# A change to a kernel

A Trainium2 kernel in Tile for eight cores. Each change is traced through the code before it is run; then its result is given, and at the end why.

## The reference

~~~python
import numpy as np
import jax
import jax.numpy as jnp
def _softmax(x, axis=-1):
    return jax.nn.softmax(x, axis=axis)
def _gelu(x):
    return jax.nn.gelu(x, approximate=True)
def _silu(x):
    return jax.nn.silu(x)
def _sigmoid(x):
    return jax.nn.sigmoid(x)
def _layernorm(x, axis=-1, eps=1e-05):
    m = jnp.mean(x, axis=axis, keepdims=True)
    v = jnp.var(x, axis=axis, keepdims=True)
    return (x - m) / jnp.sqrt(v + eps)
def _scatter_add(tgt, idx, src, axis=0):
    return tgt.at[idx].add(src)
def _segment_sum(src, seg, n):
    return jax.ops.segment_sum(src, seg, n)
kernel_name = 'mk_flamingo_gated_d1_seqx_r8_808dc8'
def setup_float32(seed: int=0):
    np.random.seed(seed)
    _w = jnp.asarray
    def _rec_inputs():
        import jax
        import jax.numpy as jnp
        _rk = jax.random.key(0)
        x = 7.22e-05 + 1 * jax.random.normal(jax.random.fold_in(_rk, 1), (2, 512, 128), jnp.float32)
        _lenS = 512 - jax.random.randint(jax.random.fold_in(_rk, 7), (2,), 0, max(1, 512 // 4) + 1, jnp.int32)
        _lenS2 = 32 - jax.random.randint(jax.random.fold_in(_rk, 8), (2,), 0, max(1, 32 // 4) + 1, jnp.int32)
        _ctx_1024P = jax.random.normal(jax.random.fold_in(_rk, 11), (2, 16, 128), jnp.float32)
        _ctx_1024c = jax.random.dirichlet(jax.random.fold_in(_rk, 511), 0.3 * jnp.ones((16,), jnp.float32), (2, 32))
        _ctx_1024t = jnp.einsum('bsk,bkd->bsd', _ctx_1024c, _ctx_1024P)
        _ctx_1024t = _ctx_1024t * jax.lax.rsqrt(jnp.mean(jnp.square(_ctx_1024t)) + 1e-12) * 0.953939
        ctx_1024 = 4.13588e-05 + 0.999923 * (_ctx_1024t + 0.3 * jax.random.normal(jax.random.fold_in(_rk, 611), (2, 32, 128), jnp.float32))
        _g = jax.random.normal(jax.random.fold_in(_rk, 9001), (2, 1), jnp.float32)
        _g = jnp.sign(_g) * jnp.maximum(jnp.abs(_g), 1.0) + (_g == 0) * 1.0
        g_xattn = _g[0]
        g_ffn = _g[1]
        return (x, ctx_1024, g_xattn, g_ffn)
    x, ctx_1024, g_xattn, g_ffn = _rec_inputs()
    def _L0_xattn_setup():
        import jax, jax.numpy as jnp
        import numpy as np
        EMBED = 128
        HEADS = 16
        HEAD_DIM = EMBED // HEADS
        key = jax.random.key(0)
        ks = jax.random.split(key, 10)
        B, N, M = (4, 256, 256)
        s = 1.0 / np.sqrt(EMBED)
        return {'xq': jax.random.normal(ks[0], (B, N, EMBED), jnp.float32), 'xk': jax.random.normal(ks[1], (B, M, EMBED), jnp.float32), 'xv': jax.random.normal(ks[2], (B, M, EMBED), jnp.float32), 'Wq': jax.random.normal(ks[3], (EMBED, EMBED), jnp.float32) * s, 'bq': jnp.zeros((EMBED,), jnp.float32), 'Wk': jax.random.normal(ks[4], (EMBED, EMBED), jnp.float32) * s, 'bk': jnp.zeros((EMBED,), jnp.float32), 'Wv': jax.random.normal(ks[5], (EMBED, EMBED), jnp.float32) * s, 'bv': jnp.zeros((EMBED,), jnp.float32), 'Wo': jax.random.normal(ks[6], (EMBED, EMBED), jnp.float32) * s}
    _L0_xattn_all = _L0_xattn_setup()
    _L0_xattn_in = {k: v for k, v in _L0_xattn_all.items() if k in ('Wq', 'bq', 'Wk', 'bk', 'Wv', 'bv', 'Wo')}
    del _L0_xattn_all
    def _L0_ffn_setup():
        import jax, jax.numpy as jnp
        import numpy as np
        HIDDEN = 128
        INTER = 512
        N_EXPERTS = 8
        TOP_K = 2
        INIT_STD = 0.02
        key = jax.random.key(0)
        ks = jax.random.split(key, 6)
        x = jax.random.normal(ks[0], (2, 128, HIDDEN), dtype=jnp.float32)
        Wg = jax.random.normal(ks[1], (N_EXPERTS, HIDDEN), dtype=jnp.float32) * INIT_STD
        W1 = jax.random.normal(ks[2], (N_EXPERTS, HIDDEN, INTER), dtype=jnp.float32) * INIT_STD
        b1 = jnp.zeros((N_EXPERTS, INTER), dtype=jnp.float32)
        W2 = jax.random.normal(ks[3], (N_EXPERTS, INTER, HIDDEN), dtype=jnp.float32) * INIT_STD
        b2 = jnp.zeros((N_EXPERTS, HIDDEN), dtype=jnp.float32)
        return {'x': x, 'Wg': Wg, 'W1': W1, 'b1': b1, 'W2': W2, 'b2': b2}
    _L0_ffn_all = _L0_ffn_setup()
    _L0_ffn_in = {k: v for k, v in _L0_ffn_all.items() if k in ('Wg', 'W1', 'b1', 'W2', 'b2')}
    del _L0_ffn_all
    return {'x': x, 'ctx_1024': ctx_1024, 'g_xattn': g_xattn, 'g_ffn': g_ffn, 'L0_xattn_Wq': _L0_xattn_in['Wq'], 'L0_xattn_bq': _L0_xattn_in['bq'], 'L0_xattn_Wk': _L0_xattn_in['Wk'], 'L0_xattn_bk': _L0_xattn_in['bk'], 'L0_xattn_Wv': _L0_xattn_in['Wv'], 'L0_xattn_bv': _L0_xattn_in['bv'], 'L0_xattn_Wo': _L0_xattn_in['Wo'], 'L0_ffn_Wg': _L0_ffn_in['Wg'], 'L0_ffn_W1': _L0_ffn_in['W1'], 'L0_ffn_b1': _L0_ffn_in['b1'], 'L0_ffn_W2': _L0_ffn_in['W2'], 'L0_ffn_b2': _L0_ffn_in['b2']}
def reference_float32(x, ctx_1024, g_xattn, g_ffn, L0_xattn_Wq, L0_xattn_bq, L0_xattn_Wk, L0_xattn_bk, L0_xattn_Wv, L0_xattn_bv, L0_xattn_Wo, L0_ffn_Wg, L0_ffn_W1, L0_ffn_b1, L0_ffn_W2, L0_ffn_b2):
    import jax
    import jax.numpy as jnp
    def _L0_xattn_ref(xq, xk, xv, Wq, bq, Wk, bk, Wv, bv, Wo):
        import jax, jax.numpy as jnp
        import numpy as np
        EMBED = 128
        HEADS = 16
        HEAD_DIM = EMBED // HEADS
        B, N, _ = xq.shape
        M = xk.shape[1]
        scale = HEAD_DIM ** (-0.5)
        q = (xq @ Wq.T + bq).reshape(B, N, HEADS, HEAD_DIM).transpose(0, 2, 1, 3)
        k = (xk @ Wk.T + bk).reshape(B, M, HEADS, HEAD_DIM).transpose(0, 2, 1, 3)
        v = (xv @ Wv.T + bv).reshape(B, M, HEADS, HEAD_DIM).transpose(0, 2, 1, 3)
        scores = jnp.einsum('bhnd,bhmd->bhnm', q, k) * scale
        weights = jax.nn.softmax(scores, axis=-1)
        out = jnp.einsum('bhnm,bhmd->bhnd', weights, v)
        out = out.transpose(0, 2, 1, 3).reshape(B, N, EMBED)
        return out @ Wo.T
    def _L0_ffn_ref(x, Wg, W1, b1, W2, b2):
        import jax, jax.numpy as jnp
        import numpy as np
        HIDDEN = 128
        INTER = 512
        N_EXPERTS = 8
        TOP_K = 2
        INIT_STD = 0.02
        orig_shape = x.shape
        xt = x.reshape(-1, HIDDEN)
        T = xt.shape[0]
        logits = xt @ Wg.T
        topk_logits, topk_idx = jax.lax.top_k(logits, TOP_K)
        w = jax.nn.softmax(topk_logits, axis=-1)
        rows = jnp.arange(T)[:, None]
        gates = jnp.zeros((T, N_EXPERTS), xt.dtype).at[rows, topk_idx].add(w)
        h = jnp.einsum('th,ehi->tei', xt, W1) + b1
        h = jax.nn.gelu(h, approximate=False)
        o = jnp.einsum('tei,eih->teh', h, W2) + b2
        y = jnp.einsum('te,teh->th', gates, o)
        return y.reshape(orig_shape)
    x = x + jnp.tanh(g_xattn[0]) * _L0_xattn_ref(_layernorm(x, axis=-1), ctx_1024, ctx_1024, L0_xattn_Wq, L0_xattn_bq, L0_xattn_Wk, L0_xattn_bk, L0_xattn_Wv, L0_xattn_bv, L0_xattn_Wo)
    x = x + jnp.tanh(g_ffn[0]) * _L0_ffn_ref(_layernorm(x, axis=-1), L0_ffn_Wg, L0_ffn_W1, L0_ffn_b1, L0_ffn_W2, L0_ffn_b2)
    return x
_drawn_inputs = setup_float32
def setup_float32(seed=0):
    import zlib
    import numpy as np
    out = dict(_drawn_inputs(seed))
    spreads = {'L0_xattn_bq': (0.0, 0.347),
     'L0_xattn_bk': (0.0, 0.8),
     'L0_xattn_bv': (0.0, 0.1),
     'L0_ffn_b1': (0.0, 0.562),
     'L0_ffn_b2': (0.0, 0.1)}
    factors = {}
    for name, (base, spread) in spreads.items():
        noise = np.random.default_rng([zlib.crc32(name.encode()), seed]).standard_normal(out[name].shape)
        drawn = base * np.exp(spread * noise) if base else spread * noise
        out[name] = jnp.asarray(drawn.astype(out[name].dtype))
    for name, factor in factors.items():
        out[name] = (out[name] * factor).astype(out[name].dtype)
    return out
def setup_inputs():
    return {k: jnp.asarray(v).astype(jnp.bfloat16) for k, v in setup_float32(0).items()}
def reference(**inputs):
    out = reference_float32(**{k: v.astype(jnp.float32) for k, v in inputs.items()})
    return jax.tree.map(lambda v: v.astype(jnp.bfloat16), out)
~~~

## The kernel

This version passes the check below.

~~~python
import numpy as np
import ml_dtypes
from concourse import mybir
import concourse.bass as bass
BF = mybir.dt.bfloat16
F32 = mybir.dt.float32
U32 = mybir.dt.uint32
ACT = mybir.ActivationFunctionType
ALU = mybir.AluOpType
AX = mybir.AxisListType
ENG = mybir.EngineType
def input_shard_spec():
    return {
        "x": (("core_a",), ("core_b", "hbm"), None),
        "ctx_1024": (("core_a",), None, None),
    }
def kernel(tc, ins, outs):
    with tc.sbuf_pool(name="sb", bufs=1) as sb, tc.psum_pool(name="ps", bufs=1) as ps:
        body(tc, ins, outs, sb, ps)
def body(tc, ins, outs, sb, ps):
    nc = tc.nc
    out = outs[0]
    x, ctx = ins["x"], ins["ctx_1024"]
    Wq, Wk, Wv, Wo = (ins["L0_xattn_" + n] for n in ("Wq", "Wk", "Wv", "Wo"))
    bq, bk, bv = (ins["L0_xattn_" + n] for n in ("bq", "bk", "bv"))
    Wg, W1, b1, W2, b2 = (ins["L0_ffn_" + n] for n in ("Wg", "W1", "b1", "W2", "b2"))
    V, A, P, T, SY = nc.vector, nc.scalar, nc.gpsimd, nc.tensor, nc.sync
    every = [sb.tile([128, 512], BF, name="every%d" % h) for h in range(2)]
    with tc.manual_schedule(engines={ENG.PE, ENG.Activation, ENG.DVE, ENG.Pool, ENG.SP}):
        def S(shape, dt, name):
            return sb.tile(shape, dt, name=name)
        allb = ps.tile([128, 8, 512], F32, name="allb")
        def bank(n, dt, name):
            return allb[:, n] if dt == F32 else allb[:, n].bitcast(dt)
        def mm(o, l, r, start, stop):
            return T.matmul(o, l, r, start=start, stop=stop, skip_group_check=True)
        x_sb = S([128, 128], BF, "x_sb")
        ctx_sb = S([128, 128], BF, "ctx_sb")
        wk_sb, wq_sb, wv_sb, wo_sb = (S([128, 128], BF, n) for n in ("wk_sb", "wq_sb", "wv_sb", "wo_sb"))
        bkc, bvc = (S([128, 1], BF, n) for n in ("bkc", "bvc"))
        bqr = S([128, 128], BF, "bqr")
        gc = S([128, 2], BF, "gc")
        b17 = S([128, 4], BF, "b17")
        BR = S([128, 512], BF, "BR")
        wg_sb = S([128, 128], BF, "wg_sb")
        b2s = S([128, 128], BF, "b2s")
        w1_sb = S([128, 8, 512], BF, "w1_sb")
        w2_sb = S([128, 8, 4, 128], BF, "w2_sb")
        dummy = S([128, 512], BF, "dummy")
        ident = S([128, 128], BF, "ident")
        perm = S([128, 2, 16, 4], BF, "perm")
        mask16 = S([128, 16], BF, "mask16")
        em = S([128, 4, 16], BF, "em")
        eps, one, mhalf = (S([128, 1], F32, n) for n in ("eps", "one", "mhalf"))
        A.preload_act_table_set("natural_log_exp_and_others")
        V.memset(dummy[:], 0.0)
        V.memset(ident[:], 0.0)
        V.memset(perm[:], 0.0)
        V.memset(mask16[:], 1.0)
        V.memset(em[:], 1.0)
        V.memset(eps[:], 1e-5)
        V.memset(one[:], 1.0)
        V.memset(mhalf[:], -0.5)
        V.memset(ctx_sb[32:64, :], 0.0)
        V.memset(ctx_sb[64:128, :], 0.0)
        V.memset(bqr[:], 0.0)
        V.memset(BR[:], 0.0)
        V.memset(wg_sb[:], 0.0)
        V.memset(b2s[:], 0.0)
        SY.dma_start(out=x_sb[:], in_=x[0])
        SY.dma_start(out=wk_sb[:], in_=Wk[:, :])
        SY.dma_start(out=ctx_sb[0:32, :], in_=ctx[0])
        SY.dma_start(out=wq_sb[:], in_=Wq[:, :])
        SY.dma_start(out=bkc[:], in_=bk[:].unsqueeze(1))
        SY.dma_start(out=bqr[0:1, :], in_=bq[:].unsqueeze(0))
        SY.dma_start(out=wv_sb[:], in_=Wv[:, :])
        SY.dma_start(out=gc[:, 0:1], in_=ins["g_xattn"][:].unsqueeze(0).to_broadcast([128, 1]))
        SY.dma_start(out=wo_sb[:], in_=Wo[:, :])
        SY.dma_start(out=wg_sb[0:8, :], in_=Wg[:, :])
        SY.dma_start(out=BR[0:8, :], in_=b1[:, :])
        SY.dma_start(out=gc[:, 1:2], in_=ins["g_ffn"][:].unsqueeze(0).to_broadcast([128, 1]))
        SY.dma_start(out=bvc[:], in_=bv[:].unsqueeze(1))
        def load_w1(e, n=2):
            SY.dma_start(out=w1_sb[:, e:e + n, :], in_=W1[e:e + n].rearrange("e h i -> h e i"))
        def load_w2(e):
            SY.dma_start(out=w2_sb[:, e:e + 2], in_=W2[e:e + 2].rearrange("e (p c) h -> p e c h", c=4))
        load_w1(0)
        SY.dma_start(out=b2s[0:8, :], in_=b2[:, :])
        load_w1(2, 4)
        SY.dma_start(out=b17[:], in_=b1[7].rearrange("(p c) -> p c", c=4))
        load_w2(0)
        load_w1(6)
        load_w2(2)
        load_w2(4)
        load_w2(6)
        P.affine_select(out=ident[:], in_=ident[:], compare_op=ALU.not_equal, fill=1.0, base=0,
                        pattern=[[-1, 128]], channel_multiplier=1)
        P.affine_select(out=perm[:], in_=perm[:], compare_op=ALU.not_equal, fill=1.0, base=0,
                        pattern=[[-4, 2], [-8, 16], [-1, 4]], channel_multiplier=1)
        permf = perm[:].rearrange("p h a b -> p (h a b)")
        P.affine_select(out=mask16[:], in_=mask16[:], compare_op=ALU.is_ge, fill=0.0, base=0,
                        pattern=[[-8, 16]], channel_multiplier=1)
        P.affine_select(out=mask16[:], in_=mask16[:], compare_op=ALU.is_ge, fill=0.0, base=7,
                        pattern=[[8, 16]], channel_multiplier=-1)
        kmask = S([128, 16, 32], BF, "kmask")
        P.tensor_copy(kmask[:], mask16[:].unsqueeze(2).to_broadcast([128, 16, 32]))
        P.affine_select(out=em[:], in_=em[:], compare_op=ALU.is_ge, fill=0.0, base=0,
                        pattern=[[128, 4], [-32, 16]], channel_multiplier=1)
        P.affine_select(out=em[:], in_=em[:], compare_op=ALU.is_ge, fill=0.0, base=31,
                        pattern=[[-128, 4], [32, 16]], channel_multiplier=-1)
        ef = S([128, 4, 16, 8], BF, "ef")
        for j in range(4):
            P.tensor_copy(ef[:, j], em[:, j].unsqueeze(2).to_broadcast([128, 16, 8]))
        iota = S([128, 8], U32, "iota")
        P.iota(iota[:], pattern=[[1, 8]], base=0, channel_multiplier=0, allow_small_or_imprecise_dtypes=True)
        tgx, tgf = S([128, 1], F32, "tgx"), S([128, 1], F32, "tgf")
        P.tensor_scalar(tgx[:], gc[:, 0:1], 30.0, None, op0=ALU.min)
        cent = S([128, 128], BF, "cent")
        V.tensor_scalar(cent[:], ident[:], -1.0 / 128, None, op0=ALU.add)
        wb = bank(7, F32, "wb")
        def warm(k, n=512):
            for _ in range(k):
                mm(wb[:, 0:n], dummy[:, 0:128], dummy[:, 0:n], True, True)
        def sel(r, n):
            return ident[:, r:r + 1].to_broadcast([128, n])
        b1v = BR[:].rearrange("e (p c) -> e p c", c=4)
        hbank = (0, 2, 4, 6, 3, 7, 5, 2)
        obank = (1, 0) * 4
        hp = {e: allb[:, b] for e, b in enumerate(hbank)}
        started = {7}
        def prefill(e, cs=(0, 1, 2, 3)):
            for c in cs:
                mm(hp[e][:, 128 * c:128 * c + 128], b1v[:, :, c], sel(e, 128), e not in started, False)
                started.add(e)
        warm(4)
        warm(2, 128)
        st1 = S([128, 6], F32, "st1")
        V.bn_stats(st1[:], x_sb[:])
        mv1 = S([128, 2], F32, "mv1")
        V.bn_aggr(mv1[:], st1[:])
        ln1 = S([128, 1], F32, "ln1")
        r1 = S([128, 1], BF, "r1")
        xc = S([128, 128], BF, "xc")
        V.tensor_scalar(xc[:], x_sb[:], mv1[:, 0:1], None, op0=ALU.subtract)
        t0 = bank(0, BF, "t0")
        T.transpose(t0[:, 0:128], wk_sb[:], ident[:])
        warm(1, 128)
        t1 = bank(3, BF, "t1")
        T.transpose(t1[:, 0:128], ctx_sb[:], ident[:])
        wkT = S([128, 128], BF, "wkT")
        A.activation(ln1[:], mv1[:, 1:2], ACT.Ln, bias=eps[:])
        A.copy(wkT[:], t0[:, 0:128])
        sd1 = S([128, 1], BF, "sd1")
        A.activation(sd1[:], ln1[:], ACT.Exp, scale=0.5)
        A.activation(r1[:], ln1[:], ACT.Exp, scale=-0.5)
        t3 = bank(1, F32, "t3")
        mm(t3[:, 0:128], xc[:], permf, True, True)
        warm(2, 128)
        t2 = bank(2, BF, "t2")
        T.transpose(t2[:, 0:128], wq_sb[:], ident[:])
        ctxT = S([128, 4, 32], BF, "ctxT")
        V.tensor_copy(ctxT[:], t1[:, 0:32].unsqueeze(1).to_broadcast([128, 4, 32]))
        wqT = S([128, 128], BF, "wqT")
        V.tensor_copy(wqT[:], t2[:, 0:128])
        xcT = S([128, 128], BF, "xcT")
        A.copy(xcT[:], t3[:, 0:128])
        kt = bank(0, F32, "kt")
        mm(kt[:, 0:32], wkT[:], ctxT[:, 0], True, True)
        rb = bank(4, F32, "rb")
        sdp = bank(5, F32, "sdp")[:, 0:128]
        mm(sdp, sd1[:].to_broadcast([128, 128]), permf, True, True)
        mm(rb[:, 0:128], r1[:].to_broadcast([128, 128]), permf, True, True)
        sdr = S([128, 128], BF, "sdr")
        V.tensor_copy(sdr[:], sdp)
        warm(2, 128)
        ktb = S([128, 32], BF, "ktb")
        A.activation(ktb[:], kt[:, 0:32], ACT.Identity, bias=bkc[:])
        rbs = S([128, 128], F32, "rbs")
        A.copy(rbs[:], rb[:, 0:128])
        q0 = bank(1, F32, "q0")
        mm(q0[:, 0:128], wqT[:], xcT[:], True, False)
        mm(q0[:, 0:128], bqr[:], sdr[:], False, True)
        warm(1, 128)
        KB = S([128, 16, 32], BF, "KB")
        KBf = KB[:].rearrange("p h m -> p (h m)")
        def mask_k(i):
            V.tensor_tensor(KB[:, 8 * i:8 * i + 8], ktb[:].unsqueeze(1).to_broadcast([128, 8, 32]),
                            kmask[:, 8 * i:8 * i + 8], op=ALU.mult)
        mask_k(0)
        seen = S([128, 1], F32, "seen")
        V.tensor_copy(seen[:], rbs[:, 0:1])
        qT = S([128, 128], BF, "qT")
        V.tensor_tensor(qT[:], q0[:, 0:128], rbs[:], op=ALU.mult)
        mask_k(1)
        nm = S([128, 16], BF, "nm")
        pT = S([128, 512], BF, "pT")
        v4 = bank(6, F32, "v4")
        v4b = S([128, 128], BF, "v4b")
        t5 = bank(5, BF, "t5")
        T.transpose(t5[:, 0:128], wv_sb[:], ident[:])
        xtp = v4[:, 384:512]
        mm(xtp, x_sb[:], permf, True, False)
        wvT = S([128, 128], BF, "wvT")
        A.copy(wvT[:], t5[:, 0:128])
        A.activation(tgx[:], tgx[:], ACT.Exp, scale=2.0)
        s0, s1 = bank(2, F32, "s0"), bank(1, F32, "s1")
        mm(s0[:, 0:128], qT[:], KBf[:, 0:128], True, True)
        mm(s1[:, 0:128], qT[:], KBf[:, 128:256], True, True)
        mm(s1[:, 128:384], qT[:], KBf[:, 256:512], False, True)
        for g, sg in enumerate((s0[:, 0:128], s1[:, 0:128], s1[:, 128:256], s1[:, 256:384])):
            V.tensor_reduce(nm[:, 4 * g:4 * g + 4], sg.rearrange("p (h m) -> p h m", h=4), AX.X, ALU.max, negate=True)
        sT = [bank(b, F32, "sT")[:, 0:128] for b in (0, 4, 5, 7)]
        for g in range(3):
            mm(sT[g], KBf[:, 128 * g:128 * g + 128], qT[:], True, False)
        mm(v4[:, 0:128], ctxT[:].rearrange("p j m -> p (j m)"), wvT[:], False, True)
        mm(sT[3], KBf[:, 384:512], qT[:], True, False)
        A.activation(tgx[:], tgx[:], ACT.Ln, bias=one[:])
        A.activation(tgx[:], tgx[:], ACT.Exp, scale=-1.0)
        P.tensor_scalar(tgx[:], tgx[:], -2.0, 1.0, op0=ALU.mult, op1=ALU.add)
        P.tensor_scalar(tgf[:], gc[:, 1:2], 30.0, None, op0=ALU.min)
        A.copy(v4b[:], v4[:, 0:128])
        xw = bank(3, F32, "xw")
        wgp, wop = xw[:, 0:64].bitcast(BF), xw[:, 128:384]
        mm(wop[:, 0:128], wo_sb[:], cent[:], True, False)
        mm(wop[:, 128:256], wo_sb[:], ident[:], False, False)
        VB = S([128, 4, 128], BF, "VB")
        V.tensor_tensor(VB[:], v4b[:].unsqueeze(1).to_broadcast([128, 4, 128]),
                        ef[:].rearrange("p j h d -> p j (h d)"), op=ALU.mult)
        xT = S([128, 128], BF, "xT")
        V.tensor_copy(xT[:], xtp)
        for g in range(4):
            for h in range(4):
                T.matmul(sT[g][32 * h:32 * h + 32, :], nm[:, 4 * g + h:4 * g + h + 1].to_broadcast([128, 32]), ident[:],
                         start=False, stop=True, tile_position=(0, 32 * h), skip_group_check=True)
            A.activation(pT[:, 128 * g:128 * g + 128], sT[g], ACT.Exp, scale=8 ** -0.5)
        T.transpose(wgp, wg_sb[:], ident[:])
        wgT = S([128, 8], BF, "wgT")
        V.tensor_copy(wgT[:], wgp[:, 0:8])
        x2c, x2r = bank(7, F32, "x2c"), bank(1, F32, "x2r")
        V.memset(x2c[:, 128:129], (128 * 1e-5) ** 0.5)
        A.activation(tgf[:], tgf[:], ACT.Exp, scale=2.0)
        smp, otp = bank(2, F32, "smp"), bank(4, F32, "otp")
        cw, b1c = S([128, 8], BF, "cw"), S([128, 8], F32, "b1c")
        def sums(j):
            mm(smp[:, 0:128], ef[:, j].rearrange("p h d -> p (h d)"), pT[:, 128 * j:128 * j + 128], j == 0, j == 3)
        def heads(j):
            mm(otp[:, 0:128], VB[:, j], pT[:, 128 * j:128 * j + 128], j == 0, j == 3)
        sums(0)
        prefill(0)
        sums(1)
        sums(2)
        sums(3)
        A.activation(smp[:, 0:128], smp[:, 0:128], ACT.Ln)
        mm(v4[:, 256:264], cent[:], wgT[:], False, True)
        mm(v4[:, 272:280], b1v[:, :, 0], ident[:, 0:8], False, True)
        for j in range(4):
            heads(j)
        woT = S([128, 264], BF, "woT")
        V.tensor_scalar(woT[:, 0:256], wop[:, 0:256], tgx[:], None, op0=ALU.mult)
        V.tensor_copy(cw[:], v4[:, 256:264])
        rsm = S([128, 128], F32, "rsm")
        A.activation(rsm[:], smp[:, 0:128], ACT.Exp, scale=-1.0)
        A.activation(tgf[:], tgf[:], ACT.Ln, bias=one[:])
        A.activation(tgf[:], tgf[:], ACT.Exp, scale=-1.0)
        P.tensor_scalar(tgf[:], tgf[:], -2.0, 1.0, op0=ALU.mult, op1=ALU.add)
        hg = S([128, 1], F32, "hg")
        P.tensor_scalar(hg[:], tgf[:], 0.5, None, op0=ALU.mult)
        bvb = bvc[:].to_broadcast([128, 128])
        x2t = allb[:, 3, 0:128]
        mm(x2c[:, 0:128], xT[:], cent[:], True, False)
        mm(x2r[:, 0:128], xT[:], ident[:], True, False)
        mm(x2t, cent[:], xT[:], True, False)
        mm(v4[:, 264:272], wo_sb[:], cw[:], False, True)
        mm(x2r[:, 128:136], xT[:], cw[:], False, False)
        prefill(6, (1, 2, 3))
        mm(x2c[:, 0:128], bvb, woT[:, 0:128], False, False)
        mm(x2t, woT[:, 0:128], bvb, False, False)
        prefill(1)
        oT = S([128, 128], BF, "oT")
        V.tensor_tensor(oT[:], otp[:, 0:128], rsm[:], op=ALU.mult)
        V.tensor_scalar(woT[:, 256:264], v4[:, 264:272], tgx[:], None, op0=ALU.mult)
        V.tensor_copy(b1c[:], v4[:, 272:280])
        mm(x2c[:, 0:128], oT[:], woT[:, 0:128], False, True)
        mm(x2t, woT[:, 0:128], oT[:], False, True)
        mm(x2r[:, 0:136], bvb, woT[:, 128:264], False, False)
        mm(x2r[:, 0:136], oT[:], woT[:, 128:264], False, False)
        prefill(2)
        sq = S([128, 129], F32, "sq")
        ss = S([128, 1], F32, "ss")
        A.activation(sq[:], x2c[:, 0:129], ACT.Square, scale=128 ** -0.5, accum_out=ss[:])
        A.preload_act_table_set("gelu_and_others")
        lg = S([128, 8], F32, "lg")
        x2ts = S([128, 128], F32, "x2ts")
        V.tensor_copy(x2ts[:], x2t)
        V.tensor_copy(lg[:], x2r[:, 128:136])
        top = S([128, 8], F32, "top")
        V.max(top[:], lg[:])
        x2s = S([128, 128], F32, "x2s")
        V.tensor_copy(x2s[:], x2r[:, 0:128])
        r2 = S([128, 1], BF, "r2")
        P.tensor_tensor(r2[:], ss[:], mhalf[:], op=ALU.pow)
        prefill(3)
        prefill(4)
        rb2 = hp[6][:, 0:128]
        mm(rb2, r2[:].to_broadcast([128, 128]), ident[:], False, True)
        prefill(5)
        ob = [allb[:, obank[e], 128 * (e // 2):][:, 0:128] for e in range(8)]
        def bias2(e):
            mm(ob[e], sel(e, 128), b2s[:], e < 2, False)
        for e in range(0, 8, 2):
            bias2(e)
        idx = S([128, 8], U32, "idx")
        V.max_index(idx[:], top[:], lg[:])
        dl, dr = S([128, 1], F32, "dl"), S([128, 1], F32, "dr")
        V.tensor_scalar(dl[:], top[:, 0:1], top[:, 1:2], -0.5, op0=ALU.subtract, op1=ALU.mult)
        m12 = S([128, 2, 8], F32, "m12")
        V.tensor_tensor(m12[:], iota[:].unsqueeze(1).to_broadcast([128, 2, 8]),
                        idx[:, 0:2].unsqueeze(2).to_broadcast([128, 2, 8]), op=ALU.is_equal)
        xmT = S([128, 128], BF, "xmT")
        V.tensor_tensor(dr[:], dl[:], r2[:], op=ALU.mult)
        V.tensor_tensor(xmT[:], rb2, x2ts[:], op=ALU.mult)
        mh = S([128, 2, 8], F32, "mh")
        V.tensor_scalar(mh[:], m12[:], hg[:], None, op0=ALU.mult)
        md, ms, G = (S([128, 8], F32, n) for n in ("md", "ms", "G"))
        V.tensor_tensor(md[:], mh[:, 1], mh[:, 0], op=ALU.subtract)
        V.tensor_tensor(ms[:], mh[:, 1], mh[:, 0], op=ALU.add)
        V.tensor_copy(rb2, b1c[:, 6:7].to_broadcast([128, 128]))
        th = S([128, 1], F32, "th")
        hT = {e: S([128, 512], BF, "hT%d" % e) for e in range(8)}
        def up(e, cs=(0, 1, 2, 3)):
            w1v = w1_sb[:, e, :].rearrange("k (p c) -> k p c", c=4)
            for c in cs:
                mm(hp[e][:, 128 * c:128 * c + 128], w1v[:, :, c], xmT[:], False, c == 3)
            if 3 in cs:
                A.activation(hT[e][:], hp[e][:], ACT.Gelu)
        acc = [x2s]
        mine = S([128, 128], BF, "mine")
        def down(e):
            for c in range(4):
                mm(ob[e], hT[e][:, 128 * c:128 * c + 128], w2_sb[:, e, c], False, c == 3)
            na = mine if e == 7 else S([128, 128], F32, "acc%d" % e)
            V.scalar_tensor_tensor(na[:], ob[e], G[:, e:e + 1], acc[0][:], op0=ALU.mult, op1=ALU.add)
            acc[0] = na
        A.activation(th[:], dr[:], ACT.Tanh)
        up(0)
        V.scalar_tensor_tensor(G[:], md[:], th[:], ms[:], op0=ALU.mult, op1=ALU.add)
        up(1)
        def bias1(cs):
            n = len(cs)
            V.tensor_copy(hp[7][:, 128 * cs[0]:128 * (cs[0] + n)].rearrange("p (c t) -> p c t", c=n),
                          b17[:, cs[0]:cs[0] + n].unsqueeze(2).to_broadcast([128, n, 128]))
        up(2)
        up(3)
        up(4, (0,))
        down(0)
        for e in range(1, 8, 2):
            bias2(e)
        bias1((0, 1))
        down(1)
        bias1((2,))
        up(4, (1, 2, 3))
        down(2)
        bias1((3,))
        up(5)
        down(3)
        up(6)
        down(4)
        up(7)
        down(5)
        down(6)
        down(7)
    with tc.collective(replica_groups=[list(range(8))], shared_outs=[e[:] for e in every], sems=2) as cc:
        for h in range(2):
            n = cc.remote_dma_broadcast_einops(every[h][:], mine[64 * h:64 * h + 64, :], remote_sem=cc.sems[h],
                                               repeat="R (a b) f -> S (R a) (b f)", sizes={"b": 4})
        for h in range(2):
            cc.wait_inc(cc.sems[h], n, acquire=[every[h][:]])
    of = out[:, :, :].flatten().rearrange("(p h f) -> h p f", p=128, h=2)
    nc.sync.dma_start(out=of[0], in_=every[0][:])
    nc.sync.dma_start(out=of[1], in_=every[1][:])
~~~

## The check

Each version is built for the chip and then run in the instruction-level simulator with its race detector on. The run must end, and the outputs must be finite and agree with the reference within bounds. A version can fail by a data race, a semaphore race, a deadlock, NaN or inf, wrong values, a read of memory that it has not written, or a refusal by the build. The simulator fills memory that was never written with NaN and refuses most reads of bytes that still belong to an earlier tile. Tile gives a tile its slot at its first write; tiles of one tag take their slots in the order in which the code first writes them, while other ready work may be reordered; a deadlock over slots is found when the kernel is built. The race detector takes semaphore waits and drains, with what follows from them, as order. Queue order serves between TensorE's matmuls and transposes, except in the row-tile case below; on another engine it does not order a compute instruction's write after an earlier compute instruction's read, whatever the distance. It also counts as data races, when nothing orders them, two engines on one PSUM bank and 32-partition quadrant, reads included; two matmuls from different row tiles of one tiling mode into one bank and quadrant; and two Pool instructions in which different Q7 cores both read or both write the same 16 partitions, the cores being counted from each operand's start partition. A wait on an engine's compute instruction covers its earlier compute instructions. Most reads of SBUF or PSUM bytes last written under another tensor's name are refused, padding included.

## Change 1, to the kernel above

~~~diff
--- before.py
+++ after.py
@@ -289,14 +289,15 @@
         ss = S([128, 1], F32, "ss")
         A.activation(sq[:], x2c[:, 0:129], ACT.Square, scale=128 ** -0.5, accum_out=ss[:])
         A.preload_act_table_set("gelu_and_others")
-        lg = S([128, 8], F32, "lg")
+        lg = x2r[:, 128:136]
         x2ts = S([128, 128], F32, "x2ts")
         V.tensor_copy(x2ts[:], x2t)
-        V.tensor_copy(lg[:], x2r[:, 128:136])
         top = S([128, 8], F32, "top")
-        V.max(top[:], lg[:])
+        V.max(top[:], lg)
         x2s = S([128, 128], F32, "x2s")
         V.tensor_copy(x2s[:], x2r[:, 0:128])
+        idx = S([128, 8], U32, "idx")
+        V.max_index(idx[:], top[:], lg)
         r2 = S([128, 1], BF, "r2")
         P.tensor_tensor(r2[:], ss[:], mhalf[:], op=ALU.pow)
         prefill(3)
@@ -309,18 +310,18 @@
             mm(ob[e], sel(e, 128), b2s[:], e < 2, False)
         for e in range(0, 8, 2):
             bias2(e)
-        idx = S([128, 8], U32, "idx")
-        V.max_index(idx[:], top[:], lg[:])
         dl, dr = S([128, 1], F32, "dl"), S([128, 1], F32, "dr")
-        V.tensor_scalar(dl[:], top[:, 0:1], top[:, 1:2], -0.5, op0=ALU.subtract, op1=ALU.mult)
         m12 = S([128, 2, 8], F32, "m12")
         V.tensor_tensor(m12[:], iota[:].unsqueeze(1).to_broadcast([128, 2, 8]),
                         idx[:, 0:2].unsqueeze(2).to_broadcast([128, 2, 8]), op=ALU.is_equal)
-        xmT = S([128, 128], BF, "xmT")
-        V.tensor_tensor(dr[:], dl[:], r2[:], op=ALU.mult)
-        V.tensor_tensor(xmT[:], rb2, x2ts[:], op=ALU.mult)
+        V.tensor_scalar(dl[:], top[:, 0:1], top[:, 1:2], -0.5, op0=ALU.subtract, op1=ALU.mult)
         mh = S([128, 2, 8], F32, "mh")
         V.tensor_scalar(mh[:], m12[:], hg[:], None, op0=ALU.mult)
+        xmT = S([128, 128], BF, "xmT")
+        for h in range(2):
+            V.tensor_tensor(xmT[:, 64 * h:64 * h + 64], rb2[:, 64 * h:64 * h + 64], x2ts[:, 64 * h:64 * h + 64],
+                            op=ALU.mult)
+        V.tensor_tensor(dr[:], dl[:], r2[:], op=ALU.mult)
         md, ms, G = (S([128, 8], F32, n) for n in ("md", "ms", "G"))
         V.tensor_tensor(md[:], mh[:, 1], mh[:, 0], op=ALU.subtract)
         V.tensor_tensor(ms[:], mh[:, 1], mh[:, 0], op=ALU.add)
@@ -329,8 +330,11 @@
         hT = {e: S([128, 512], BF, "hT%d" % e) for e in range(8)}
         def up(e, cs=(0, 1, 2, 3)):
             w1v = w1_sb[:, e, :].rearrange("k (p c) -> k p c", c=4)
-            for c in cs:
-                mm(hp[e][:, 128 * c:128 * c + 128], w1v[:, :, c], xmT[:], False, c == 3)
+            n = 64 if e == 0 else 128
+            for h in range(128 // n):
+                for c in cs:
+                    mm(hp[e][:, 128 * c + n * h:128 * c + n * h + n], w1v[:, :, c], xmT[:, n * h:n * h + n],
+                       False, c == 3)
             if 3 in cs:
                 A.activation(hT[e][:], hp[e][:], ACT.Gelu)
         acc = [x2s]
~~~

### Trace

1. Diff, in order.
- Hunk 1: `lg` becomes the view `x2r[:, 128:136]` (bank 1, fp32 columns 128 to 135). The SBUF tile and its copy go. `V.max` takes the view. `idx` and `V.max_index` move ahead of the Pool `pow` and of the prefills.
- Hunk 2: the old `max_index` goes. `dl` moves after `m12`, and `dr` after `xmT`. `xmT` is written in two column halves from `rb2` (bank 5) and `x2ts`.
- Hunk 3: `up(0)` runs eight matmuls of 64 columns into bank 0. The other experts keep n = 128.

2. Who writes the bytes that `lg` names? `mm(x2r[:, 0:128], xT[:], ident[:], True, False)` clears bank 1's bits and writes columns 0 to 127. `mm(x2r[:, 128:136], xT[:], cw[:], False, False)` then overwrites columns 128 to 135, whose bits are clear. The two `x2r[:, 0:136]` matmuls add the bias and `oT` terms. All four precede `V.max` in the code, and the removed copy read the same final fp32 values. The bytes belong to `allb` throughout, so no other tensor's name is involved.

3. Are the new operands legal? `V.max(top[:], lg)` has one fp32 PSUM input and an SBUF output. `V.max_index(idx[:], top[:], lg)` has `top` in SBUF and `lg` in PSUM. The Trainium skill's PSUM page limits a VectorE instruction to one tensor input from PSUM, and exempts the MATCH_VALUE_LOAD + FIND_INDEX_8 pair from that limit. Here only one input is in PSUM anyway. Reads need element alignment: byte 512 of the bank is a multiple of 4. `idx` is U32 in SBUF. Each input holds 8 elements per partition. The operands are admissible.

4. Can bank 1 be overwritten between `max` and `max_index`? `obank = (1, 0) * 4`, so `ob[0]`, `ob[2]`, `ob[4]` and `ob[6]` all lie in bank 1. `bias2(0)` has start=True, since `e < 2`, and writes columns 0 to 127. `bias2(2)` has start=False and writes columns 128 to 255, exactly over `lg`. Had `max_index` stayed at its old place, after `for e in range(0, 8, 2): bias2(e)`, it would have read bias rows. The diff moves it above that loop, directly after the `x2s` copy. The reads of bank 1 thus come in the order max, x2s, max_index, all before `bias2(0)` in the code. The generated dependencies make the TensorE write wait for those reads, the last being `max_index`. That wait also covers the earlier Vector instructions. The overwrite suspicion is answered by the moved line.

5. Does TensorE use bank 1 from elsewhere meanwhile? `hbank = (0, 2, 4, 6, 3, 7, 5, 2)`. Prefill(3) goes to bank 6, prefill(4) to bank 3, prefill(5) to bank 7, and `rb2` is in bank 5. Prefill(2), just before, uses bank 4. None touches bank 1. ScalarE's Square reads `x2c` in bank 7. No two engines share bank 1 while the reads run.

6. Could the extra wait close a cycle? On Vector, `max_index` needs `top` and bank 1, both already available; it waits for nothing issued later on TensorE. `xmT` needs `rb2`. On TensorE, `rb2` follows prefill(3) (bank 6, after the `b1c` read) and prefill(4) (bank 3, after the `x2ts` copy). Those reads precede `xmT` on Vector. `rb2` also needs `r2`, from Pool, whose input `ss` comes from ScalarE's Square. `bias2(0)` stands after `rb2` and waits only on `max_index`. `mh` now precedes `xmT` and needs `hg` from Pool, whose chain runs through `tgf` and was issued earlier. There is no cycle.

7. Reordered Vector lines. `m12` reads `idx[:, 0:2]`, written by the moved `max_index`, and `iota`. `dl` reads `top[:, 0:1]` and `top[:, 1:2]`, written by `max`. `dr` reads `dl` and `r2` after both producers. `mh` reads `m12` and `hg`. Every read still follows its writer in the code. The Vector skill page warns that queue order does not make a same-engine read after write safe; here the read-after-write edges are tracked and get semaphores from Tile, inside this schedule as for the other tiles.

8. The halves of `xmT`. At h = 0 columns 0 to 63 of `rb2` and `x2ts` are read and columns 0 to 63 of `xmT` written; h = 1 does 64 to 127. Together they cover all 128. One operand is in PSUM, the other in SBUF. Later `V.tensor_copy(rb2, b1c[:, 6:7]...)` overwrites bank 5, columns 0 to 127. Is it ordered after both reads? It overlaps both access patterns, so the write-after-read edges reach both halves. It still comes after `ms` in the code, with both halves ahead of it.

9. `up(0)` by hand: n = 64, `range(2)`.
- h = 0: c = 0 writes columns 0 to 63 of bank 0, c = 1 columns 128 to 191, c = 3 columns 384 to 447. The moving operand is `xmT[:, 0:64]`.
- h = 1: c = 0 writes 64 to 127, c = 3 writes 448 to 511, from `xmT[:, 64:128]`.
The eight ranges cover 0 to 511 once each. The stationary operand `w1v[:, :, c]` is 128 by 128, so each output is [128, 64]. Prefill(0) wrote all 512 columns, start=True only on c = 0; start is False here, so the bits are set and each matmul adds. `stop` has no effect on the bits, as the skill's PSUM page says.

10. Overlap of PE and Vector there. TensorE may run h = 0 while Vector writes `xmT` columns 64 to 127: disjoint bytes. TensorE writes bank 0 while Vector reads bank 5: different banks. If dependencies were tracked by the whole tile, TensorE would only start later. Gelu follows all eight matmuls and reads the whole of bank 0. `bias2(1)`, which clears bank 0 with start=True, still follows that Gelu's read and `down(0)`.

11. For e = 1 to 7, n = 128 and `range(1)`: the old loop exactly. `up(4, (0,))` and then `up(4, (1, 2, 3))` keep their columns. The names `h` and `n` are local to `up`; the outer `h` is reset by its own loops before later use. No leftover `lg[:]` indexing matters, since both uses were changed to `lg`.

12. Weighing. The values are the same fp32 numbers, and the sums over k are unchanged by the column split. The riskiest new access is `max_index` reading bank 1, columns 128 to 135, under the approaching `bias2(2)`; the placement of `V.max_index(idx[:], top[:], lg)` before that loop closes it. The remaining doubt is some builder rule on these operands that no printed line shows. The forecast is a pass.

Verdict before the run: it passes the check (chance of passing: 88 in 100).

### Result

The version passed the check.

## Why change 1 passed

A near version gave wrong values:

~~~text
AssertionError: relative error 1.148084e-01 > 2e-2
assert 0.11480839026095149 < 0.02
~~~

From that version to this one:

~~~diff
--- before.py
+++ after.py
@@ -297,4 +297,6 @@
         x2s = S([128, 128], F32, "x2s")
         V.tensor_copy(x2s[:], x2r[:, 0:128])
+        idx = S([128, 8], U32, "idx")
+        V.max_index(idx[:], top[:], lg)
         r2 = S([128, 1], BF, "r2")
         P.tensor_tensor(r2[:], ss[:], mhalf[:], op=ALU.pow)
@@ -309,11 +311,11 @@
         for e in range(0, 8, 2):
             bias2(e)
-        idx = S([128, 8], U32, "idx")
-        V.max_index(idx[:], top[:], lg)
         dl, dr = S([128, 1], F32, "dl"), S([128, 1], F32, "dr")
-        V.tensor_scalar(dl[:], top[:, 0:1], top[:, 1:2], -0.5, op0=ALU.subtract, op1=ALU.mult)
         m12 = S([128, 2, 8], F32, "m12")
         V.tensor_tensor(m12[:], iota[:].unsqueeze(1).to_broadcast([128, 2, 8]),
                         idx[:, 0:2].unsqueeze(2).to_broadcast([128, 2, 8]), op=ALU.is_equal)
+        V.tensor_scalar(dl[:], top[:, 0:1], top[:, 1:2], -0.5, op0=ALU.subtract, op1=ALU.mult)
+        mh = S([128, 2, 8], F32, "mh")
+        V.tensor_scalar(mh[:], m12[:], hg[:], None, op0=ALU.mult)
         xmT = S([128, 128], BF, "xmT")
         for h in range(2):
@@ -321,6 +323,4 @@
                             op=ALU.mult)
         V.tensor_tensor(dr[:], dl[:], r2[:], op=ALU.mult)
-        mh = S([128, 2, 8], F32, "mh")
-        V.tensor_scalar(mh[:], m12[:], hg[:], None, op0=ALU.mult)
         md, ms, G = (S([128, 8], F32, n) for n in ("md", "ms", "G"))
         V.tensor_tensor(md[:], mh[:, 1], mh[:, 0], op=ALU.subtract)
~~~

`lg` is no longer a copy but the view `x2r[:, 128:136]`, so the logits exist only in bank 1. The easiest place to break is the life of those columns. `obank = (1, 0) * 4` puts `ob[0]`, `ob[2]`, `ob[4]` and `ob[6]` in bank 1. `bias2(0)` has start=True and clears the bank's bits. `bias2(2)` then overwrites columns 128 to 255, over `lg`.

What keeps it right is `V.max_index(idx[:], top[:], lg)` standing before `for e in range(0, 8, 2): bias2(e)`. Tile tracks the overlap in code order, so the bias write waits for that read.

The near version has `max_index` after that loop. It is then ordered after `bias2(2)` and searches the first eight values of row 2 of `b2`, the same on every partition, for the maxima in `top`, which came from the logits. So `idx` is wrong, and with it `m12`, `mh` and `G`. That gives finite gates with the wrong experts or none, and the message's relative error of 1.148084e-01. No race is reported, because the order is enforced, only at the wrong place. The exact `idx` values are not printed.

The `dl` and `mh` moves in the same near diff keep every read after its writer, so they are not the cause. In the kernel before the change, the SBUF copy `V.tensor_copy(lg[:], x2r[:, 128:136])` gave the protection.

The rule comes from the code and is confirmed by the message. The result on a chip is not run.

The trace in hindsight. The forecast was right. Step 4 decided it: it computed that `bias2(2)` covers `lg` and stated that at its old place `max_index` "would have read bias rows", which is the near version's fault.

Step 6 is false in "waits only on `max_index`": `bias2(0)` is also the first reader of `b2s`, so it waits for `SY.dma_start(out=b2s[0:8, :], in_=b2[:, :])` too. That load depends on nothing later, so no cycle arises and the conclusion stands.

The pass settles step 12's doubt about a builder rule on the PSUM operands of `max` and `max_index`, and for the simulator the split `up(0)` of steps 9 and 10. No step rested on left-out lines.

To carry over. When a copy out of PSUM is replaced by a view of the bank, list every later write to that bank with its columns, and check that each read through the view stands before the first overlapping write in the code; Tile enforces the order written, even when it is the wrong one.
